# A change to a kernel

A Trainium2 kernel in raw Bass. Each change is traced through the code before it is run; then its result is given, and at the end why.

## The inputs

The reference program's inputs, by name, type and shape:

~~~text
x: float32 [4, 512, 256]
ctx_1024: float32 [4, 512, 256]
L0_xattn_Wq: float32 [256, 256]
L0_xattn_bq: float32 [256]
L0_xattn_Wk: float32 [256, 256]
L0_xattn_bk: float32 [256]
L0_xattn_Wv: float32 [256, 256]
L0_xattn_bv: float32 [256]
L0_xattn_Wo: float32 [256, 256]
L0_xattn_bo: float32 [256]
L0_ffn_gate_w: float32 [8, 256]
L0_ffn_gate_b: float32 [8]
L0_ffn_w0: float32 [8, 512, 256]
L0_ffn_b0: float32 [8, 512]
L0_ffn_w1: float32 [8, 512, 256]
L0_ffn_b1: float32 [8, 512]
L0_ffn_w2: float32 [8, 256, 512]
L0_ffn_b2: float32 [8, 256]
~~~

## The kernel

This version passes the check below. Parts that the changes do not touch are left out, as marked.

~~~python
from contextlib import ExitStack
import concourse.bass as bass
from concourse import mybir
P = 128
ALU = mybir.AluOpType
ACT = mybir.ActivationFunctionType
F32 = mybir.dt.float32
F32R = mybir.dt.float32r
BF16 = mybir.dt.bfloat16
I32 = mybir.dt.int32
U32 = mybir.dt.uint32
AX_X = mybir.AxisListType.X
B, L, D = 4, 512, 256
H, HD = 16, 16
E, FH = 8, 512
TOPK = 3
HALF = L // 2
DT = D // P
TILES = B * L // P
TPB = L // P
NPAIR = B * H
EPS = 1e-5
KINDS = 4
# ... lines 24 to 34 stand in the diff
C_TABS = C_INV + KINDS * 256
C_ID = 0
C_IND = C_ID + P
C_TRI = C_IND + 16
C_ONE = C_TRI + P
C_IOTA = C_ONE + P
C_PART = C_IOTA + P
C_THR = C_PART + 1
C_TILE = C_THR + TILES
C_ROW = C_TILE + TILES
C_END = C_ROW + 1
def build(nc, x, ctx_in, wqkvo, bqk, bvo, gate_w, gate_b, w_01, w_2, b_ffn, tabs, const, out):
    with ExitStack() as ctx:
        def sem(name):
            return ctx.enter_context(nc.semaphore(name))
        KB16 = TILES * D * 4
        AT_WH, AT_WL, AT_W2 = 0, E * W01 * 4, 2 * E * W01 * 4
        AT_C, AT_F = AT_WH + E * W01 * 2, AT_WH + E * W01 * 2 + KB16
# ... lines 53 to 59 stand in the diff
        AT_CST = AT_BHOT + RING * P * 4
        AT_SMALL = (AT_CST + C_END * 4 + 31) // 32 * 32
        base = (nc.sbuf_base + 31) // 32 * 32
        def at(name, offset, shape, dt=F32):
            return nc.alloc_sbuf_tensor_at(name, shape, dt, offset=base + offset)
        small_at = [AT_SMALL]
        def small(name, shape, dt=F32):
            t = at(name, small_at[0], shape, dt)
            n = 4
            for m in shape[1:]:
                n *= m
            small_at[0] += (n + 31) // 32 * 32
            return t
        wh = at("wh", AT_WH, [P, E * W01], F32R)
        wl = at("wl", AT_WL, [P, E * W01], F32R)
        w2 = at("w2", AT_W2, [P, E * W2])
        tab = at("tab", AT_TABS, [P, C_TABS])
        cst = at("cst", AT_CST, [P, C_END])
# ... lines 78 to 81 left out
        before = cst[:, C_TRI:C_ONE]
        ones = cst[:, C_ONE:C_IOTA]
        iota = cst[:, C_IOTA:C_PART]
        part_no = cst[:, C_PART:C_THR]
        thresholds = cst[:, C_THR:C_TILE]
        tile_no = cst[:, C_TILE:C_ROW]
        bias_row = cst[:, C_ROW:C_END]
        w_att = at("w_att", AT_WATT, [P, 4, DT, D])
        wq, wk, wv, wo = (w_att[:, n] for n in range(4))
        gw = small("gw", [P, DT, E])
        gb = small("gb", [P, E])
        qk_bias = small("qk_bias", [P, 2, DT])
        v_bias = at("v_bias", AT_RT, [1, D])
        o_bias = at("o_bias", AT_RT + 1024, [P, D])
        pt = at("pt", AT_RT + 2048, [P, KINDS, NPAIR])
        w_t = at("w_t", AT_RT + 3072, [P, 4, NPAIR])
# ... lines 98 to 104 stand in the diff
        buf_f = at("buf_f", AT_F, [P, TILES * D])
        buf_g = at("buf_g", AT_G, [P, TILES * D])
        HALF_E = DT * FH
        EARLY = 4
        raw_a = [at(f"raw_a{n}", AT_G + n * HALF_E * 4, [P, HALF_E])[:, :] for n in range(4)]
# ... lines 110 to 116 stand in the diff
        q_spec = [buf_d[:, n * 2048:n * 2048 + 1024].rearrange("p (c f) -> p c f", c=DT) for n in range(2)]
        k_spec = [buf_d[:, n * 2048 + 1024:n * 2048 + 2048].rearrange("p (c f) -> p c f", c=DT) for n in range(2)]
# ... lines 119 to 121 left out
        uv_c = buf_f[:, :].rearrange("p (b o c d) -> p b o c d", b=B, o=2, c=2)
# ... lines 123 to 132 left out
        c_mask = buf_d[0:NPAIR, 4 * W_:4 * W_ + L]
        c_w = buf_d[0:NPAIR, 5 * W_:5 * W_ + L]
        w_uv = buf_d[0:NPAIR, 6 * W_:6 * W_ + L]
        top8 = small("top8", [P, 8])
        top3 = small("top3", [P, 8])
        t_neg = small("t_neg", [P, 4])
        t_exp = small("t_exp", [P, 4])
        nyq = small("nyq", [P, DT])
        stats = small("stats", [P, TILES, 6])
        moments = small("moments", [P, TILES, 2])
# ... lines 143 to 187 stand in the diff
        s_bias = sem("s_bias")
        s_prod, s_heads, s_pt = sem("s_prod"), sem("s_heads"), sem("s_pt")
        s_corr, s_ceo = sem("s_corr"), sem("s_ceo")
        s_neg, s_exp, s_wuv = sem("s_neg"), sem("s_exp"), sem("s_wuv")
        s_wtr, s_wt, s_wsp, s_wse, s_wtab = sem("s_wtr"), sem("s_wt"), sem("s_wsp"), sem("s_wse"), sem("s_wtab")
        s_yre, s_yim, s_vb = sem("s_yre"), sem("s_yim"), sem("s_vb")
# ... lines 194 to 209 stand in the diff
            n = [0]
            def link(ins):
                n[0] += 1
                ins.then_inc(step, 1)
                eng.wait_ge(step, n[0])
            return link
        N_C, N_X, N_QK = DT * B, 2 * DT * B, 4 * DT * B
        FILLS = N_QK + 2 * B
        @block.sync
# ... lines 219 to 227 stand in the diff
                sp.dma_start(raw_a[n % 4], w_01[n // 2][:, (n % 2) * HALF_E:(n % 2 + 1) * HALF_E]).then_inc(
                    s_raw[n % 4], 16)
            sp.wait_ge(s_lo, 2 * EARLY)
            sp.dma_start(bias_raw[0:E, :], b_ffn).then_inc(s_fb, 16)
            sp.dma_start(bias_raw[32:32 + E, :], b_ffn).then_inc(s_fb, 16)
            for n in range(2 * EARLY, 2 * E):
                m = n - 2 * EARLY
                if m == 0:
# ... lines 236 to 250 stand in the diff
            def split_lo(n, raw):
# ... lines 252 to 258 stand in the diff
                nc.gpsimd.tensor_tensor(uv_c[:, b, 1], lo, hi, ALU.subtract).then_inc(s_uvc, 1)
            pool.wait_ge(s_small, 16 * 5)
            nc.gpsimd.tensor_scalar(qk_bias[:, :, :], qk_bias[:, :, :], float(L), None, ALU.mult).then_inc(s_bias, 1)
            nc.gpsimd.tensor_scalar(v_bias[:, :], v_bias[:, :], float(L), None, ALU.mult).then_inc(s_bias, 1)
            for n in range(2 * EARLY):
                split_lo(n, raw_a[n % 4])
            pool.wait_ge(s_xn, B)
            for t in range(TILES):
                nc.gpsimd.tensor_tensor(xs[:, t, :], xs[:, t, :], o_bias[:, :], ALU.add).then_inc(s_xbo, 1)
# ... lines 268 to 285 left out
            def z_second(b):
                for jt in range(DT):
# ... lines 288 to 290 left out
                    nc.gpsimd.tensor_tensor(zt[:, jt, b, HALF:L], z[:, 0:HALF], z[:, HALF:L],
                                            ALU.subtract).then_inc(s_zt2, 1)
# ... lines 293 to 300 left out
            for n in range(2 * EARLY, 2 * E):
                split_lo(n, raw_b[n % 2])
            def gather(i):
                nc.gpsimd.indirect_dma_start(
# ... lines 305 to 319 stand in the diff
                    pool.wait_ge(s_sc, 16 * i)
                nc.gpsimd.indirect_dma_start(
                    out=out_rows, out_offset=bass.IndirectOffsetOnAxis(idx[:, 1, i:i + 1], axis=0),
                    in_=yb[i % RING], in_offset=None, bounds_check=B * L - 1, oob_is_err=False,
                    compute_op=ALU.add).then_inc(s_sc, 16)
# ... lines 325 to 334 stand in the diff
            act.dma_start(gw[:, :, :], gate_w.rearrange("(c p) e -> p c e", p=P)).then_inc(s_small, 16)
            act.dma_start(gb[:, :], gate_b.broadcast_to([P, E])).then_inc(s_small, 16)
            def copy(o, i):
                return nc.scalar.activation(o, i, ACT.Copy)
            def split_hi(n, raw, ready, count):
                act.wait_ge(ready, count)
                copy(wh[:, n * HALF_E:(n + 1) * HALF_E], raw[:, :]).then_inc(s_hi, 1)
# ... lines 342 to 346 left out
            def norm(n, src, dst, done):
                b = n % B
                act.wait_ge(s_rstd, n + 1)
                for t in range(b * TPB, (b + 1) * TPB):
                    ins = nc.scalar.activation(dst[:, t, 0:D], src[:, t, :], ACT.Identity,
                                               scale=rstd[:, t:t + 1], bias=nmr[:, t:t + 1])
                ins.then_inc(done, 1)
            def evacuate(n):
                act.wait_ge(s_fill, n + 1)
                bank = ps[n % 4]
                if n < N_C:
                    dst = c_spec[:, n % DT, n // DT, :]
# ... lines 359 to 365 stand in the diff
                    if b == 0 and m == 0:
                        act.wait_ge(s_uvx, 2 * B)
# ... lines 368 to 373 left out
                copy(dst, bank[:, :]).then_inc(s_evac, 1)
# ... lines 375 to 392 left out
            copy(pt[:, :, :].rearrange("p k n -> p (k n)"), ps[4][:, 0:KINDS * NPAIR]).then_inc(s_pt, 1)
            act.wait_ge(s_corr, 1)
            nc.scalar.activation(c_eo, ps[5][0:NPAIR, :], ACT.Copy, scale=1.0 / HD).then_inc(s_ceo, 1)
# ... lines 396 to 398 left out
            nc.scalar.activation(c_exp, corr[:, 0:L], ACT.Exp, bias=t_neg[0:NPAIR, 0:1]).then_inc(s_exp, 1)
# ... lines 400 to 405 left out
            copy(w_t[:, :, :].rearrange("p c n -> p (c n)"), ps[6][:, 0:4 * NPAIR]).then_inc(s_wt, 1)
            act.wait_ge(s_wsp, 1)
            copy(w_spec[:, :, :].rearrange("p k n -> p (k n)"), ps[7][:, 0:KINDS * NPAIR]).then_inc(s_wse, 1)
            def z_out(b):
                for n in range(b * DT, (b + 1) * DT):
# ... lines 411 to 414 left out
                    copy(z_tmp[n % 4], ps[n % 4][:, :]).then_inc(s_zc, 1)
            def gate_out(b):
                for n in (2 * b, 2 * b + 1):
                    act.wait_ge(s_gt, n + 1)
                    if n == 0:
                        act.wait_ge(s_lo, 2 * EARLY)
                    if n >= 2:
                        act.wait_ge(s_lg, n - 1)
                    copy(gate_t[:, n % 2].rearrange("p c t -> p (c t)"), ps[n % 2][:, :]).then_inc(s_gtc, 1)
# ... lines 424 to 427 left out
            norm(B, xs, xn2, s_xn2)
            for b in range(1, B):
                root(B + b)
# ... lines 431 to 476 stand in the diff
                for n in range(RING):
                    step(i0 + n, n)
            for n in range(RING):
                step(BLOCKS - RING + n, n, ahead=RING - n)
        @block.vector
        def _(dve):
            link = chain(dve, v_step)
            tt, ts = nc.vector.tensor_tensor, nc.vector.tensor_scalar
            def ln_stats(b, src):
# ... lines 486 to 492 left out
                ts(var[:, c], moments[:, c, 1], EPS, None, ALU.add).then_inc(s_var, 1)
            def ln_scale(n):
# ... lines 495 to 498 left out
                link(tt(ltmp[:, c], rstd[:, c], rstd[:, c], ALU.mult))
                link(tt(ltmp[:, c], ltmp[:, c], var[:, c], ALU.mult))
                link(ts(ltmp[:, c], ltmp[:, c], -0.5, 1.5, ALU.mult, ALU.add))
                link(tt(rstd[:, c], rstd[:, c], ltmp[:, c], ALU.mult))
                nc.vector.scalar_tensor_tensor(out=nmr[:, c], in0=moments[:, c, 0], scalar=-1.0,
                                               in1=rstd[:, c], op0=ALU.mult, op1=ALU.mult).then_inc(s_rstd, 1)
            def uv(b):
                dve.wait_ge(s_xn, b + 1)
                lo, hi = xn[:, b * TPB:b * TPB + 2, :], xn[:, b * TPB + 2:b * TPB + 4, :]
# ... lines 508 to 513 stand in the diff
                if b:
                    ln_scale(b - 1)
                if b > 1:
                    uv(b - 2)
            ln_scale(B - 1)
            uv(B - 2)
            uv(B - 1)
# ... lines 521 to 552 left out
            ts(t_neg[0:NPAIR, 0:1], top8[0:NPAIR, 0:1], -1.0, None, ALU.mult).then_inc(s_neg, 1)
# ... lines 554 to 561 left out
            tt(w_uv[:, 0:HALF], c_w[:, 0:HALF], c_w[:, HALF:L], ALU.add).then_inc(s_wuv, 1)
            tt(w_uv[:, HALF:L], c_w[:, 0:HALF], c_w[:, HALF:L], ALU.subtract).then_inc(s_wuv, 1)
# ... lines 564 to 592 left out
            def z_first(b):
                for jt in range(DT):
# ... lines 595 to 597 left out
                    tt(zt[:, jt, b, 0:HALF], z[:, 0:HALF], z[:, HALF:L], ALU.add).then_inc(s_zt, 1)
            def residual(b):
                for m in range(2):
# ... lines 601 to 603 left out
                    tt(v, v, ps[4 + n % 4][:, :], ALU.add).then_inc(s_x1, 1)
                dve.wait_ge(s_x1, 2 * (b + 1))
# ... lines 606 to 626 left out
            for r in (0, 32):
                ins = nc.vector.tensor_copy(bias_hi[r:r + E, :], bias_raw[r:r + E, :])
# ... lines 629 to 634 stand in the diff
                return a.unsqueeze(2).broadcast_to([P, TILES, E])
            def over_t(a):
                return a.unsqueeze(1).broadcast_to([P, TILES, E])
            dve.wait_ge(s_lg, TILES // 2)
            link(tt(te(lg), te(ps[2][:, 0:TILES * E]), over_t(gb[:, :]), ALU.add))
            for src, mask, k in ((lg, m1, 0), (lg2, m2, 1)):
                link(nc.vector.tensor_reduce(r16[:, k, :], te(src), AX_X, ALU.max))
                link(tt(te(rtmp), te(src), over_e(r16[:, k, :]), ALU.is_equal))
                link(nc.vector.scalar_tensor_tensor(out=te(cand), in0=te(rtmp), scalar=-float(E),
                                                    in1=over_t(iota[:, 0:E]), op0=ALU.mult, op1=ALU.add))
                link(nc.vector.tensor_reduce(r16[:, 4 + k, :], te(cand), AX_X, ALU.min))
                link(tt(te(mask), te(cand), over_e(r16[:, 4 + k, :]), ALU.is_equal))
                if k == 0:
                    link(nc.vector.scalar_tensor_tensor(out=lg2, in0=mask, scalar=PAD, in1=lg,
                                                        op0=ALU.mult, op1=ALU.add))
            tt(r16[:, 2, :], r16[:, 1, :], r16[:, 0, :], ALU.subtract).then_inc(s_m12, 1)
            link(tt(rtmp, m1, m2, ALU.add))
            nc.vector.tensor_copy(cand, rtmp).then_inc(s_hot, 1)
            dve.wait_ge(s_rexp, 1)
# ... lines 654 to 664 stand in the diff
            link(nc.vector.tensor_copy(cum_a, ps[3][:, P:2 * P]))
            src, dst = cum_a, cum_b
            sh = 1
            while sh < TILES:
                w = sh * E
                nc.vector.tensor_copy(dst[:, 0:w], src[:, 0:w])
                link(tt(dst[:, w:], src[:, w:], src[:, 0:TILES * E - w], ALU.add))
# ... lines 672 to 693 left out
            nc.vector.tensor_copy(eb_i[:, :], eb[:, :]).then_inc(s_slot, 1)
            ts(e_hot[:, :], eb[:, :], bias_row, None, ALU.is_equal).then_inc(s_slot, 1)
            link(tt(rank, rank, src, ALU.add))
            link(tt(rank, rank, tot, ALU.subtract))
            link(nc.vector.scalar_tensor_tensor(out=te(rank), in0=over_t(r8[:, 3, :]), scalar=float(P),
                                                in1=te(rank), op0=ALU.mult, op1=ALU.add))
            for k, mask in enumerate((m1, m2)):
                link(tt(rtmp, mask, rank, ALU.mult))
                link(nc.vector.tensor_reduce(slot_f[:, k * TILES:(k + 1) * TILES], te(rtmp), AX_X, ALU.add))
            link(nc.vector.tensor_copy(slot_i[:, 0, :], slot_f[:, :]))
# ... lines 704 to 755 stand in the diff
            for n in range(RING):
                step(BLOCKS - RING + n, n, ahead=RING - n)
        @block.tensor
        def _(pe):
            mm = nc.tensor.matmul
            fills = [0]
            def fill_start():
                if fills[0] >= 4:
                    pe.wait_ge(s_evac, fills[0] - 3)
# ... lines 765 to 773 stand in the diff
                            for c in range(2):
# ... lines 775 to 783 stand in the diff
                    for jt in range(DT):
                        pe.wait_ge(s_prod, 2 * DT * b + DT * r + jt + 1)
                        for o in range(2):
                            k = 2 * o + r
                            dst = ps[4][:, k * NPAIR + b * H + jt * 8:k * NPAIR + b * H + jt * 8 + 8]
# ... lines 789 to 794 stand in the diff
                        bank = fill_start()
                        for dt in range(DT):
                            ins = mm(bank[:, :], w[:, dt, jt * P:(jt + 1) * P], spec[:, dt, b, :],
                                     start=(dt == 0), stop=(dt == DT - 1))
                        ins.then_inc(s_fill, 1)
                if b:
# ... lines 801 to 806 stand in the diff
                             start=(r == 0), stop=(r == 1))
            ins.then_inc(s_corr, 1)
            for b in range(B):
                for o in range(2):
                    bank = fill_start()
                    for r in range(2):
                        k = 2 * o + r
                        for dt in range(DT):
                            ins = mm(bank[:, r * 256:(r + 1) * 256], c_spec[:, dt, b, k * P:(k + 1) * P],
# ... lines 816 to 842 left out
            def out_proj(b):
                pe.wait_ge(s_zt, DT * (b + 1))
                pe.wait_ge(s_zt2, DT * (b + 1))
                for m in range(2):
# ... lines 847 to 849 left out
                    if n >= 4:
                        pe.wait_ge(s_x1, n - 3)
                    for t in range(2):
                        for jt in range(DT):
                            at = (2 * m + t) * P
# ... lines 855 to 871 left out
            for n in range(TILES // 2):
                pe.wait_ge(s_xn2, n // 2 + 1)
                if n >= 2:
                    pe.wait_ge(s_gtc, n - 1)
                for t in range(2):
                    for c in range(DT):
                        ins = nc.tensor.transpose(ps[n % 2][:, (t * DT + c) * P:(t * DT + c + 1) * P],
                                                  xn2[:, 2 * n + t, c * P:(c + 1) * P], ident)
                ins.then_inc(s_gt, 1)
                if n:
                    gate_rows(n - 1)
            gate_rows(TILES // 2 - 1)
# ... lines 884 to 896 stand in the diff
                    pe.wait_ge(s_xtc, i)
                for c in range(DT):
                    ins = nc.tensor.transpose(ps[4][:, c * P:(c + 1) * P], xg[n][:, c * P:(c + 1) * P], ident)
                ins.then_inc(s_xtp, 1)
            def hidden(half, n, bank, e, done):
                mm(bank[:, :], bhot[n][:, :], f_bias[:, half * FH:(half + 1) * FH], start=True, stop=False)
                for c in range(DT):
                    cols = bass.ds(e * W01 + (half * DT + c) * FH, FH)
                    mm(bank[:, :], xt_hi[:, c, :], wl[:, cols], start=False, stop=False)
                    mm(bank[:, :], xt_hi[:, c, :], wh[:, cols], start=False, stop=False)
                    ins = mm(bank[:, :], xt_lo[:, c, :], wh[:, cols], start=False, stop=(c == DT - 1))
                ins.then_inc(done, 1)
            def act_in(i, n):
                pe.wait_ge(s_act, i + 1)
# ... lines 911 to 924 stand in the diff
            def h1_part(i, n, e):
                pe.wait_ge(s_bh, i + 1)
                pe.wait_ge(s_xtc, i + 1)
                if not (isinstance(i, int) and i == 0):
                    pe.wait_ge(s_sil, i)
                hidden(1, n, ps[0], e, s_h1)
            def h0_part(i, n, e):
                if not (isinstance(i, int) and i == 0):
                    pe.wait_ge(s_act, i)
                hidden(0, n, ps[2], e, s_h0)
            def step(i, n, turn, ahead=RING):
                m, k = (n + 1) % RING, (n + 2) % RING
                if ahead > 1:
                    e = expert(i + 1)
                    h1_part(i + 1, m, e)
                act_in(i, n)
                if ahead > 1:
# ... lines 942 to 956 stand in the diff
                for n in range(RING):
                    step(i0 + n, n, i0 // RING)
            for n in range(RING):
                step(BLOCKS - RING + n, n, BLOCKS // RING - 1, ahead=RING - n)
_OUTS = [((B, L, D), "float32")]
def tables():
    import numpy as np
    c, tab = np.zeros((P, C_END)), np.zeros((P, C_TABS))
    f, t = np.arange(P), np.arange(HALF)
# ... lines 966 to 974 left out
    inv[0, 0] = 1.0 / L
    inv[1, 0] = alt / L
    tab[:, C_FWD:C_INV] = fwd.reshape(2, 2, P, 2 * P).transpose(2, 0, 1, 3).reshape(P, -1)
    tab[:, C_INV:C_TABS] = inv.transpose(1, 0, 2).reshape(P, -1)
    c[:, C_ID:C_IND] = np.eye(P)
    c[:, C_IND:C_IND + 8] = np.arange(P)[:, None] // HD == np.arange(8)[None]
    c[:, C_IND + 8:C_TRI] = -c[:, C_IND:C_IND + 8]
    c[:, C_TRI:C_ONE] = np.arange(P)[:, None] < np.arange(P)[None]
    c[:, C_ONE:C_IOTA] = 1
# ... lines 984 to 990 stand in the diff
def kernel(**inputs):
# ... lines 992 to 998 left out
    tabs, const = tables()
# ... lines 1000 to 1021 left out
~~~

## The check

Each version is built for the chip and then run in the instruction-level simulator with its race detector on. The run must end, and the outputs must be finite and agree with the reference within bounds. A version can fail by a data race, a semaphore race, a deadlock, NaN or inf, wrong values, a read of memory that it has not written, or a refusal by the build. The simulator fills memory that was never written with NaN and refuses most reads of bytes that still belong to an earlier tile.

## Change 1, to the kernel above

~~~diff
--- before.py
+++ after.py
@@ -24,11 +24,11 @@
 BLOCKS = (2 * B * L + E * (P - 1)) // P
 RING = 3
 BLOCKS_PAD = BLOCKS + 2
-ROW = D + E
 W01 = 2 * DT * FH
 W2 = (FH // P) * D
 BCOLS = 2 * FH + D
 FAR = 4096.0
+HOTS = 3
 PAD = -3.0e38
 C_FWD = 0
 C_INV = C_FWD + 4 * 256
@@ -53,7 +53,7 @@
         AT_D, AT_E = AT_WL + E * W01 * 2, AT_WL + E * W01 * 2 + KB16
         AT_XS, AT_G = AT_W2, AT_W2 + KB16
         AT_B = AT_W2 + E * W2 * 4
-        AT_TABS = AT_B + TILES * ROW * 4
+        AT_TABS = AT_B + TILES * D * 4
         AT_WATT = AT_TABS + C_TABS * 4
         AT_RT = AT_WATT + 4 * DT * D * 4
         AT_BHOT = AT_RT + 12 * TILES * E * 4
@@ -98,7 +98,7 @@
         w_spec = at("w_spec", AT_RT + 4096, [P, KINDS, NPAIR])
         w_re2 = at("w_re2", AT_RT + 5120, [P, 2, NPAIR])
         xs = at("xs", AT_XS, [P, TILES, D])
-        buf_b = at("buf_b", AT_B, [P, TILES * ROW])
+        buf_b = at("buf_b", AT_B, [P, TILES * D])
         buf_c = at("buf_c", AT_C, [P, TILES * D])
         buf_d = at("buf_d", AT_D, [P, TILES * D])
         buf_e = at("buf_e", AT_E, [P, TILES * D])
@@ -110,7 +110,7 @@
         raw_b = [at(f"raw_b{n}", AT_WATT + n * HALF_E * 4, [P, HALF_E])[:, :] for n in range(2)]
         xn = buf_b[:, 0:TILES * D].rearrange("p (t d) -> p t d", d=D)
         v_spec = buf_b[:, 0:B * KINDS * D].rearrange("p (b k j) -> p b k j", b=B, k=KINDS)
-        xn2 = buf_b[:, :].rearrange("p (t r) -> p t r", r=ROW)
+        xn2 = xn
         cs = buf_c[:, :].rearrange("p (t d) -> p t d", d=D)
         x_spec = buf_c[:, :].rearrange("p (c b f) -> p c b f", c=DT, b=B)
         uv_x = buf_d[:, :].rearrange("p (b o c d) -> p b o c d", b=B, o=2, c=2)
@@ -143,45 +143,52 @@
         ln = small("ln", [P, 5, TILES])
         var, sd, rstd, nmr, ltmp = (ln[:, n] for n in range(5))
         warm = small("warm", [P, 1])
-        rt = at("rt", AT_RT, [P, 12, TILES * E])
+        rt = at("rt", AT_RT, [P, 10, TILES * E])
         lg, lg2, m1, m2, cum_a, cum_b, tot, rank, rtmp, cand = (rt[:, n] for n in range(10))
-        r16 = small("r16", [P, 8, TILES])
+        r16 = small("r16", [P, 9, TILES])
         r8 = small("r8", [P, 6, E])
         nbt = small("nbt", [P, E * TILES])
         slot_f = small("slot_f", [P, 2 * TILES])
         slot_i = small("slot_i", [P, 3, 2 * TILES], I32)
-        slot_b = small("slot_b", [P, 2, 2 * TILES])
-        pos_hot = buf_g[:, 0:2 * TILES * P // 2].bitcast(BF16).rearrange("p (n s) -> p n s", s=P)
-        blk_hot = buf_g[:, TILES * P:TILES * P + 2 * TILES * 3 * BLOCKS // 2].bitcast(BF16).rearrange(
-            "p (n v s) -> p n v s", v=3, s=BLOCKS)
-        eb_t = buf_g[:, 0:BLOCKS_PAD * E]
+        slot_b = small("slot_b", [P, 2, 2 * TILES], BF16)
+        iota_b = small("iota_b", [P, P], BF16)
+        tile_b = small("tile_b", [P, TILES], BF16)
+        g_part = small("g_part", [P, HOTS, 2 * TILES], BF16)
+        g_rest = small("g_rest", [P, 2 * TILES])
+        NS = 2 * TILES
+        hots = at("hots", AT_B, [P, NS * (P + HOTS * BLOCKS)], BF16)
+        pos_hot = hots[:, 0:NS * P].rearrange("p (n s) -> p n s", s=P)
+        blk_hot = hots[:, NS * P:].rearrange("p (v n s) -> p v n s", v=HOTS, s=BLOCKS)
+        eb_t = buf_g[:, 2560:2560 + BLOCKS_PAD * E]
         eb = small("eb", [P, BLOCKS_PAD])
         eb_i = small("eb_i", [P, BLOCKS_PAD], I32)
         e_hot = small("e_hot", [P, BLOCKS_PAD])
         idx_f = small("idx_f", [P, 3, BLOCKS])
+        slot_gate = small("slot_gate", [P, BLOCKS_PAD])
         idx = small("idx", [P, 2, BLOCKS_PAD], I32)
         gate_t = buf_g[:, 0:1024].rearrange("p (n c t) -> p n c t", n=2, c=DT * 2)
         bias_raw = buf_g[0:64, 1024:1024 + BCOLS]
         bias_hi = at("bias_hi", AT_G + 4 * (1024 + BCOLS), [64, BCOLS], F32R)
         gate_w_of = [small(f"gate_w_of{n}", [P, 1]) for n in range(RING)]
-        ring = at("ring", AT_B, [P, RING * (FH + D + ROW) + FH])
-        sil = [ring[:, n * FH:(n + 1) * FH] for n in range(RING)]
-        act_t = ring[:, RING * FH:(RING + 1) * FH].rearrange("p (c t) -> p c t", c=FH // P)
-        YB_AT = (RING + 1) * FH
-        yb = [ring[:, YB_AT + n * D:YB_AT + (n + 1) * D] for n in range(RING)]
-        XG_AT = YB_AT + RING * D
-        xg = [ring[:, XG_AT + n * ROW:XG_AT + (n + 1) * ROW] for n in range(RING)]
+        sil = [at(f"sil{n}", AT_B + n * FH * 4, [P, FH])[:, :] for n in range(RING)]
+        act_hi = at("act_hi", AT_B + RING * FH * 4, [P, FH // P, P], F32R)
+        act_lo = at("act_lo", AT_B + (RING + 1) * FH * 4, [P, FH // P, P], F32R)
+        w2_hi = at("w2_hi", AT_B + (RING + 2) * FH * 4, [P, W2], F32R)
+        w2_lo = at("w2_lo", AT_RT, [P, W2], F32R)
+        xg = [at(f"xg{n}", AT_WATT + n * D * 4, [P, D])[:, :] for n in range(RING)]
+        yb = [at(f"yb{n}", AT_WATT + (RING + n) * D * 4, [P, D])[:, :] for n in range(RING)]
         xt_hi = at("xt_hi", AT_TABS, [P, DT, P], F32R)
         xt_lo = at("xt_lo", AT_TABS + D * 4, [P, DT, P], F32R)
         f_bias = at("f_bias", AT_TABS + 2 * D * 4, [P, BCOLS], F32R)
         bhot = [at(f"bhot{n}", AT_BHOT + n * P * 4, [P, P], F32R) for n in range(RING)]
-        xn2_dram = nc.dram_tensor("xn2_dram", [B * L, ROW], F32).ap()
+        xn2_dram = nc.dram_tensor("xn2_dram", [B * L, D], F32).ap()
         out_rows = out.rearrange("b l d -> (b l) d")
         ps = [ctx.enter_context(nc.psum_tensor(f"ps{n}", [P, 512], F32)) for n in range(8)]
+        s_fwd, s_inv = sem("s_fwd"), sem("s_inv")
         s_cst, s_watt, s_small, s_fb = sem("s_cst"), sem("s_watt"), sem("s_small"), sem("s_fb")
         s_x = [sem(f"s_xin{b}") for b in range(B)]
         s_c = [sem(f"s_cin{b}") for b in range(B)]
-        s_uvc, s_uvx = sem("s_uvc"), sem("s_uvx")
+        s_uvc0, s_uvc, s_uvx = sem("s_uvc0"), sem("s_uvc"), sem("s_uvx")
         s_xn, s_xbo = sem("s_xn"), sem("s_xbo")
         s_var, s_sd = sem("s_var"), sem("s_sd")
         s_fill, s_evac = sem("s_fill"), sem("s_evac")
@@ -194,16 +201,18 @@
         s_z, s_zc, s_zt, s_o, s_x1 = sem("s_z"), sem("s_zc"), sem("s_zt"), sem("s_o"), sem("s_x1")
         s_xn2, s_gt, s_gtc, s_lg = sem("s_xn2"), sem("s_gt"), sem("s_gtc"), sem("s_lg")
         s_m12, s_rexp, s_hot, s_rank = sem("s_m12"), sem("s_rexp"), sem("s_hot"), sem("s_rank")
-        s_wcol, s_rowd, s_outd = sem("s_wcol"), sem("s_rowd"), sem("s_outd")
+        s_rowd, s_outd = sem("s_rowd"), sem("s_outd")
         s_slot, s_idxp, s_idx = sem("s_slot"), sem("s_idxp"), sem("s_idx")
+        s_gparts, s_gp, s_gs = sem("s_gparts"), sem("s_gp"), sem("s_gs")
         v_step, p_step = sem("v_step"), sem("p_step")
         s_raw = [sem(f"s_raw{n}") for n in range(6)]
-        s_hi, s_lo, s_w2, s_xth, s_gate = sem("s_hi"), sem("s_lo"), sem("s_w2"), sem("s_xth"), sem("s_gate")
+        s_hi, s_lo, s_w2, s_xth = sem("s_hi"), sem("s_lo"), sem("s_w2"), sem("s_xth")
         s_rstd, s_warm, s_used, s_zt2 = sem("s_rstd"), sem("s_warm"), sem("s_used"), sem("s_zt2")
         s_xg = [sem(f"s_xg{n}") for n in range(RING)]
         s_xtp, s_xtc, s_bh = sem("s_xtp"), sem("s_xtc"), sem("s_bh")
         s_h1, s_h0, s_sil, s_act = sem("s_h1"), sem("s_h0"), sem("s_sil"), sem("s_act")
-        s_atp, s_atc, s_yp, s_yb = sem("s_atp"), sem("s_atc"), sem("s_yp"), sem("s_yb")
+        s_w2h, s_w2l, s_atp, s_ath, s_atl = sem("s_w2h"), sem("s_w2l"), sem("s_atp"), sem("s_ath"), sem("s_atl")
+        s_yp, s_yb = sem("s_yp"), sem("s_yb")
         s_sc = sem("s_sc")
         block = ctx.enter_context(nc.Block())
         def chain(eng, step):
@@ -219,9 +228,15 @@
         def _(sp):
             cv = ctx_in.rearrange("b (a p) d -> b p a d", p=P)
             xv = x.rearrange("b (a p) d -> b p a d", p=P)
-            for b in range(B):
-                sp.dma_start(cs[:, b * TPB:(b + 1) * TPB, :], cv[b]).then_inc(s_c[b], 16)
-                sp.dma_start(xs[:, b * TPB:(b + 1) * TPB, :], xv[b]).then_inc(s_x[b], 16)
+            for b in range(B + 1):
+                if b < B:
+                    sp.dma_start(cs[:, b * TPB:(b + 1) * TPB, :], cv[b]).then_inc(s_c[b], 16)
+                if b:
+                    sp.dma_start(xs[:, (b - 1) * TPB:b * TPB, :], xv[b - 1]).then_inc(s_x[b - 1], 16)
+            sp.dma_start(w_att[:, :, :, :].rearrange("p n c j -> p n (c j)"),
+                         wqkvo.rearrange("n p m -> p n m")).then_inc(s_watt, 16)
+            sp.dma_start(cst[:, :], const).then_inc(s_cst, 16)
+            sp.dma_start(tab[:, C_INV:C_TABS], tabs[:, C_INV:C_TABS]).then_inc(s_inv, 16)
             for n in range(2 * EARLY):
                 if n >= 4:
                     sp.wait_ge(s_lo, n - 3)
@@ -236,15 +251,18 @@
                     sp.wait_ge(s_o, TILES // 2)
                 if m == 2:
                     ov = out.rearrange("b (a p) d -> b p a d", p=P)
-                    for b in range(B):
-                        sp.wait_ge(s_x1, 2 * (b + 1))
-                        sp.dma_start(ov[b], xs[:, b * TPB:(b + 1) * TPB, :]).then_inc(s_outd, 16)
+                    nv = xn2_dram.rearrange("(b a p) d -> b p a d", b=B, p=P)
+                    for b in range(B + 1):
+                        if b < B:
+                            sp.wait_ge(s_x1, 2 * (b + 1))
+                            sp.dma_start(ov[b], xs[:, b * TPB:(b + 1) * TPB, :]).then_inc(s_outd, 16)
+                        if b:
+                            sp.wait_ge(s_xn2, b)
+                            sp.dma_start(nv[b - 1], xn2[:, (b - 1) * TPB:b * TPB, :]).then_inc(s_rowd, 16)
                 if m >= 2:
                     sp.wait_ge(s_lo, n - 1)
                 sp.dma_start(raw_b[m % 2], w_01[n // 2][:, (n % 2) * HALF_E:(n % 2 + 1) * HALF_E]).then_inc(
                     s_raw[4 + m % 2], 16)
-            sp.wait_ge(s_wcol, 1)
-            sp.dma_start(xn2_dram.rearrange("(t p) r -> p t r", p=P), xn2).then_inc(s_rowd, 16)
         @block.gpsimd
         def _(pool):
             link = chain(pool, p_step)
@@ -252,7 +270,7 @@
                 pool.wait_ge(s_hi, n + 1)
                 c = slice(n * HALF_E, (n + 1) * HALF_E)
                 nc.gpsimd.tensor_tensor(wl[:, c], raw[:, :], wh[:, c].bitcast(F32), ALU.subtract).then_inc(s_lo, 1)
-            for b in range(B):
+            for b in range(1, B):
                 pool.wait_ge(s_c[b], 16)
                 lo, hi = cs[:, b * TPB:b * TPB + 2, :], cs[:, b * TPB + 2:b * TPB + 4, :]
                 nc.gpsimd.tensor_tensor(uv_c[:, b, 0], lo, hi, ALU.add).then_inc(s_uvc, 1)
@@ -305,15 +323,17 @@
                     out=xg[i % RING], out_offset=None, in_=xn2_dram,
                     in_offset=bass.IndirectOffsetOnAxis(idx[:, 0, i:i + 1], axis=0)).then_inc(s_xg[i % RING], 16)
             pool.wait_ge(s_idx, 1)
-            pool.wait_ge(s_rowd, 16)
+            pool.wait_ge(s_rowd, 16 * B)
+            pool.wait_ge(s_lo, 2 * E)
             for i in range(RING):
                 gather(i)
-            pool.wait_ge(s_gate, 1)
+            pool.wait_ge(s_xtp, 1)
             gather(RING)
             pool.wait_ge(s_outd, 16 * B)
+            pool.wait_ge(s_idx, 2)
             for i in range(BLOCKS):
                 if i + RING + 1 < BLOCKS:
-                    pool.wait_ge(s_gate, i + 2)
+                    pool.wait_ge(s_xtp, i + 2)
                     gather(i + RING + 1)
                 pool.wait_ge(s_yb, i + 1)
                 if i:
@@ -325,10 +345,7 @@
             pool.wait_ge(s_sc, 16 * BLOCKS)
         @block.scalar
         def _(act):
-            act.dma_start(tab[:, :], tabs).then_inc(s_cst, 16)
-            act.dma_start(cst[:, :], const).then_inc(s_cst, 16)
-            act.dma_start(w_att[:, :, :, :].rearrange("p n c j -> p n (c j)"),
-                          wqkvo.rearrange("n p m -> p n m")).then_inc(s_watt, 16)
+            act.dma_start(tab[:, 0:C_INV], tabs[:, 0:C_INV]).then_inc(s_fwd, 16)
             act.dma_start(qk_bias[:, :, :].rearrange("p n c -> p (n c)"), bqk).then_inc(s_small, 16)
             act.dma_start(v_bias[:, :], bvo[0:1, :]).then_inc(s_small, 16)
             act.dma_start(o_bias[:, :], bvo[1:2, :].broadcast_to([P, D])).then_inc(s_small, 16)
@@ -359,7 +376,8 @@
                 elif n < N_X:
                     m = n - N_C
                     if m == 0:
-                        act.wait_ge(s_uvc, 2 * B)
+                        act.wait_ge(s_uvc0, 2)
+                        act.wait_ge(s_uvc, 2 * (B - 1))
                     dst = x_spec[:, m % DT, m // DT, :]
                 elif n < N_QK:
                     b, m = divmod(n - N_X, 2 * DT)
@@ -431,46 +449,61 @@
                 if b > 1:
                     gate_out(b - 2)
                 norm(B + b, xs, xn2, s_xn2)
+            def late_hi(n):
+                split_hi(n, raw_b[n % 2], s_raw[4 + n % 2], 16 * ((n - 2 * EARLY) // 2 + 1))
+            late_hi(2 * EARLY)
             gate_out(B - 2)
+            late_hi(2 * EARLY + 1)
             gate_out(B - 1)
+            late_hi(2 * EARLY + 2)
+            act.wait_ge(s_outd, 16 * B)
+            act.dma_start(w2[:, 0:E * W2 // 2].rearrange("p (e w) -> p e w", w=W2),
+                          w_2[0:E // 2].rearrange("e p w -> p e w")).then_inc(s_w2, 16)
+            late_hi(2 * EARLY + 3)
             warm_up(ACT.Exp, 3)
             act.wait_ge(s_m12, 1)
             nc.scalar.activation(r16[:, 3, :], r16[:, 2, :], ACT.Exp).then_inc(s_rexp, 1)
             warm_up(ACT.Silu, 4)
-            for n in range(2 * EARLY, 2 * E):
-                split_hi(n, raw_b[n % 2], s_raw[4 + n % 2], 16 * ((n - 2 * EARLY) // 2 + 1))
-            def xt_out(i, n):
-                e = act.value_load(eb_i[0:1, bass.ds(i, 1)], min_val=0, max_val=E - 1)
+            for n in range(2 * EARLY + 4, 2 * E):
+                late_hi(n)
+            act.wait_ge(s_slot, 2)
+            act.dma_start(w2[:, E * W2 // 2:].rearrange("p (e w) -> p e w", w=W2),
+                          w_2[E // 2:E].rearrange("e p w -> p e w")).then_inc(s_w2, 16)
+            def xt_out(i):
                 act.wait_ge(s_xtp, i + 1)
                 copy(xt_hi[:, :, :].rearrange("p c t -> p (c t)"), ps[4][:, 0:D]).then_inc(s_xth, 1)
-                if not (isinstance(i, int) and i < RING):
-                    act.wait_ge(s_yb, i - RING + 1)
-                copy(gate_w_of[n][:, :], xg[n][:, bass.ds(D + e, 1)]).then_inc(s_gate, 1)
+            def w2_high(i):
+                e = act.value_load(eb_i[0:1, bass.ds(i, 1)], min_val=0, max_val=E - 1)
+                if not (isinstance(i, int) and i == 0):
+                    act.wait_ge(s_yp, i)
+                copy(w2_hi[:, :], w2[:, bass.ds(e * W2, W2)]).then_inc(s_w2h, 1)
             def silu(i, n):
                 act.wait_ge(s_h1, i + 1)
                 nc.scalar.activation(sil[n], ps[0][:, :], ACT.Silu).then_inc(s_sil, 1)
+            def act_high(i):
+                act.wait_ge(s_atp, i + 1)
+                copy(act_hi[:, :, :].rearrange("p c t -> p (c t)"), ps[5][:, :]).then_inc(s_ath, 1)
             def y_out(i, n):
                 act.wait_ge(s_yp, i + 1)
-                act.wait_ge(s_gate, i + 1)
-                nc.scalar.activation(yb[n], ps[6][:, 0:D], ACT.Copy, scale=gate_w_of[n][:, :]).then_inc(s_yb, 1)
-            act.wait_ge(s_outd, 16 * B)
-            act.dma_start(w2[:, 0:E * W2 // 2].rearrange("p (e w) -> p e w", w=W2),
-                          w_2[0:E // 2].rearrange("e p w -> p e w")).then_inc(s_w2, 16)
-            act.wait_ge(s_idxp, 1)
-            act.dma_start(w2[:, E * W2 // 2:].rearrange("p (e w) -> p e w", w=W2),
-                          w_2[E // 2:E].rearrange("e p w -> p e w")).then_inc(s_w2, 16)
-            act.wait_ge(s_slot, 2)
-            xt_out(0, 0)
+                nc.scalar.activation(yb[n], ps[6][:, 0:D], ACT.Copy,
+                                     scale=slot_gate[:, bass.ds(i, 1)]).then_inc(s_yb, 1)
+            xt_out(0)
+            act.wait_ge(s_gs, 1)
             silu(0, 0)
-            xt_out(1, 1)
+            act.wait_ge(s_w2, 32)
+            w2_high(0)
+            xt_out(1)
             def step(i, n, ahead=RING, reused=True):
                 if ahead > 1:
                     silu(i + 1, (n + 1) % RING)
+                act_high(i)
                 if ahead > 2:
-                    xt_out(i + 2, (n + 2) % RING)
+                    xt_out(i + 2)
                 if reused:
                     act.wait_ge(s_sc, 16 * (i + 1 - RING))
                 y_out(i, n)
+                if ahead > 1:
+                    w2_high(i + 1)
             for n in range(RING):
                 step(n, n, reused=False)
             with act.Fori(RING, BLOCKS - RING, RING) as i0:
@@ -508,6 +541,9 @@
                 tt(uv_x[:, b, 0], lo, hi, ALU.add).then_inc(s_uvx, 1)
                 tt(uv_x[:, b, 1], lo, hi, ALU.subtract).then_inc(s_uvx, 1)
             nc.vector.memset(warm[:, :], 0.0).then_inc(s_warm, 1)
+            dve.wait_ge(s_c[0], 16)
+            tt(uv_c[:, 0, 0], cs[:, 0:2, :], cs[:, 2:4, :], ALU.add).then_inc(s_uvc0, 1)
+            tt(uv_c[:, 0, 1], cs[:, 0:2, :], cs[:, 2:4, :], ALU.subtract).then_inc(s_uvc0, 1)
             for b in range(B):
                 dve.wait_ge(s_x[b], 16)
                 ln_stats(b, xs)
@@ -629,6 +665,26 @@
             link(ins)
             nc.vector.tensor_copy(f_bias[0:E, :], bias_hi[0:E, :])
             link(tt(f_bias[32:32 + E, :], bias_raw[32:32 + E, :], bias_hi[32:32 + E, :].bitcast(F32), ALU.subtract))
+            def bias_hot(i, n):
+                ts(bhot[n][:, :], ones, e_hot[:, bass.ds(i, 1)], None, ALU.mult).then_inc(s_bh, 1)
+            def xt_low(i):
+                dve.wait_ge(s_xth, i + 1)
+                tt(xt_lo[:, :, :].rearrange("p c t -> p (c t)"), ps[4][:, 0:D],
+                   xt_hi[:, :, :].rearrange("p c t -> p (c t)").bitcast(F32), ALU.subtract).then_inc(s_xtc, 1)
+            def gate(i, n):
+                dve.wait_ge(s_sil, i + 1)
+                dve.wait_ge(s_h0, i + 1)
+                tt(sil[n], sil[n], ps[2][:, :], ALU.mult).then_inc(s_act, 1)
+            def w2_low(i):
+                e = dve.value_load(eb_i[0:1, bass.ds(i, 1)], min_val=0, max_val=E - 1)
+                dve.wait_ge(s_w2h, i + 1)
+                tt(w2_lo[:, :], w2[:, bass.ds(e * W2, W2)], w2_hi[:, :].bitcast(F32), ALU.subtract).then_inc(s_w2l, 1)
+            def act_low(i):
+                dve.wait_ge(s_ath, i + 1)
+                tt(act_lo[:, :, :].rearrange("p c t -> p (c t)"), ps[5][:, :],
+                   act_hi[:, :, :].rearrange("p c t -> p (c t)").bitcast(F32), ALU.subtract).then_inc(s_atl, 1)
+            nc.vector.tensor_copy(iota_b[:, :], iota)
+            nc.vector.tensor_copy(tile_b[:, :], tile_no)
             def te(a):
                 return a.rearrange("p (t e) -> p t e", e=E)
             def over_e(a):
@@ -654,11 +710,6 @@
             link(ts(r16[:, 4, :], r16[:, 3, :], 1.0, None, ALU.add))
             link(nc.vector.reciprocal(r16[:, 5, :], r16[:, 4, :]))
             link(tt(r16[:, 6, :], r16[:, 3, :], r16[:, 5, :], ALU.mult))
-            tt(te(cum_a), te(m1), over_e(r16[:, 5, :]), ALU.mult)
-            link(tt(te(cum_b), te(m2), over_e(r16[:, 6, :]), ALU.mult))
-            dve.wait_ge(s_xn2, B)
-            tt(xn2[:, :, D:ROW], te(cum_a), te(cum_b), ALU.add).then_inc(s_wcol, 1)
-            dve.wait_ge(s_wcol, 1)
             dve.wait_ge(s_rank, 1)
             nc.vector.tensor_copy(rank, ps[3][:, 0:P])
             nc.vector.tensor_copy(tot, ps[3][:, P:2 * P])
@@ -704,52 +755,53 @@
             nc.vector.tensor_single_scalar(slot_i[:, 1, :], slot_i[:, 0, :], 7, ALU.arith_shift_right)
             link(nc.vector.tensor_single_scalar(slot_i[:, 2, :], slot_i[:, 0, :], P - 1, ALU.bitwise_and))
             link(nc.vector.tensor_copy(slot_b[:, :, :], slot_i[:, 1:3, :]))
-            NS = 2 * TILES
-            link(tt(blk_hot[:, :, 0, :], slot_b[:, 0, :].unsqueeze(2).broadcast_to([P, NS, BLOCKS]),
-                    iota[:, 0:BLOCKS].unsqueeze(1).broadcast_to([P, NS, BLOCKS]), ALU.is_equal))
-            ts(blk_hot[:, :, 1, :], blk_hot[:, :, 0, :], part_no, None, ALU.mult)
+            dve.wait_ge(s_rowd, 16 * B)
+            hot = blk_hot[:, 2]
+            link(tt(hot, slot_b[:, 0, :].unsqueeze(2).broadcast_to([P, NS, BLOCKS]),
+                    iota_b[:, 0:BLOCKS].unsqueeze(1).broadcast_to([P, NS, BLOCKS]), ALU.is_equal))
+            ts(blk_hot[:, 0], hot, part_no, None, ALU.mult)
             for k in range(2):
                 sl = slice(k * TILES, (k + 1) * TILES)
-                tt(blk_hot[:, sl, 2, :], blk_hot[:, sl, 0, :],
-                   tile_no.unsqueeze(2).broadcast_to([P, TILES, BLOCKS]), ALU.mult)
-            for k in range(2):
-                sl = slice(k * TILES, (k + 1) * TILES)
+                tt(blk_hot[:, 1, sl], hot[:, sl],
+                   tile_b[:, :].unsqueeze(2).broadcast_to([P, TILES, BLOCKS]), ALU.mult)
                 tt(pos_hot[:, sl, :], slot_b[:, 1, sl].unsqueeze(2).broadcast_to([P, TILES, P]),
-                   iota.unsqueeze(1).broadcast_to([P, TILES, P]), ALU.is_equal).then_inc(s_slot, 1)
+                   iota_b[:, :].unsqueeze(1).broadcast_to([P, TILES, P]), ALU.is_equal).then_inc(s_slot, 1)
             nc.vector.memset(idx[:, :, BLOCKS:BLOCKS_PAD], 0)
+            nc.vector.memset(slot_gate[:, BLOCKS:BLOCKS_PAD], 0)
+            link(nc.vector.tensor_copy(g_part[:, 0, :], r16[:, 5:7, :].rearrange("p k t -> p (k t)")))
+            link(tt(g_rest[:, :], r16[:, 5:7, :].rearrange("p k t -> p (k t)"), g_part[:, 0, :], ALU.subtract))
+            link(nc.vector.tensor_copy(g_part[:, 1, :], g_rest[:, :]))
+            link(tt(g_rest[:, :], g_rest[:, :], g_part[:, 1, :], ALU.subtract))
+            link(nc.vector.tensor_copy(g_part[:, 2, :], g_rest[:, :]))
             dve.wait_ge(s_idxp, 1)
-            link(nc.vector.tensor_copy(idx_f[:, :, :].rearrange("p v s -> p (v s)"), ps[3][:, 0:3 * BLOCKS]))
-            link(nc.vector.scalar_tensor_tensor(out=idx_f[:, 1, :], in0=idx_f[:, 2, :], scalar=float(P),
-                                                in1=idx_f[:, 1, :], op0=ALU.mult, op1=ALU.add))
-            nc.vector.tensor_copy(idx[:, 0, 0:BLOCKS], idx_f[:, 1, :])
-            link(ts(idx_f[:, 0, :], idx_f[:, 0, :], -FAR, FAR, ALU.mult, ALU.add))
-            link(tt(idx_f[:, 1, :], idx_f[:, 1, :], idx_f[:, 0, :], ALU.add))
-            nc.vector.tensor_copy(idx[:, 1, 0:BLOCKS], idx_f[:, 1, :]).then_inc(s_idx, 1)
-            def bias_hot(i, n):
-                ts(bhot[n][:, :], ones, e_hot[:, bass.ds(i, 1)], None, ALU.mult).then_inc(s_bh, 1)
-            def xt_low(i):
-                dve.wait_ge(s_xth, i + 1)
-                tt(xt_lo[:, :, :].rearrange("p c t -> p (c t)"), ps[4][:, 0:D],
-                   xt_hi[:, :, :].rearrange("p c t -> p (c t)").bitcast(F32), ALU.subtract).then_inc(s_xtc, 1)
-            def gate(i, n):
-                dve.wait_ge(s_sil, i + 1)
-                dve.wait_ge(s_h0, i + 1)
-                tt(sil[n], sil[n], ps[2][:, :], ALU.mult).then_inc(s_act, 1)
-            def act_out(i, n):
-                dve.wait_ge(s_atp, i + 1)
-                nc.vector.tensor_copy(act_t.rearrange("p c t -> p (c t)"), ps[5][:, :]).then_inc(s_atc, 1)
+            ts(idx_f[:, 0, :], ps[3][:, BLOCKS:2 * BLOCKS], float(P), -float(P), ALU.mult, ALU.add)
+            link(nc.vector.tensor_copy(idx_f[:, 2, :], ps[3][:, 0:BLOCKS]))
+            link(tt(idx_f[:, 0, :], idx_f[:, 0, :], idx_f[:, 2, :], ALU.add))
+            ts(idx[:, 0, 0:BLOCKS], idx_f[:, 0, :], 0.0, None, ALU.max).then_inc(s_idx, 1)
+            link(ts(idx_f[:, 1, :], idx_f[:, 0, :], 0.0, FAR, ALU.is_lt, ALU.mult))
+            tt(idx[:, 1, 0:BLOCKS], idx_f[:, 1, :], idx_f[:, 0, :], ALU.add).then_inc(s_idx, 1)
+            for v in range(HOTS):
+                tt(blk_hot[:, v], hot, g_part[:, v, :].unsqueeze(2).broadcast_to([P, NS, BLOCKS]),
+                   ALU.mult).then_inc(s_gparts, 1)
             bias_hot(0, 0)
             xt_low(0)
+            bias_hot(1, 1)
+            dve.wait_ge(s_gp, 1)
+            nc.vector.tensor_reduce(slot_gate[:, 0:BLOCKS],
+                                    ps[3][:, 0:HOTS * BLOCKS].rearrange("p (v s) -> p s v", v=HOTS),
+                                    AX_X, ALU.add).then_inc(s_gs, 1)
             gate(0, 0)
-            bias_hot(1, 1)
+            w2_low(0)
             xt_low(1)
             def step(i, n, ahead=RING):
-                act_out(i, n)
+                act_low(i)
                 if ahead > 1:
                     gate(i + 1, (n + 1) % RING)
                 if ahead > 2:
                     bias_hot(i + 2, (n + 2) % RING)
                     xt_low(i + 2)
+                if ahead > 1:
+                    w2_low(i + 1)
             with dve.Fori(0, BLOCKS - RING, RING) as i0:
                 for n in range(RING):
                     step(i0 + n, n)
@@ -765,9 +817,12 @@
                 bank = ps[fills[0] % 4]
                 fills[0] += 1
                 return bank
-            def spectra(uv, ready):
+            def spectra(uv, ready, first_apart):
                 for b in range(B):
-                    pe.wait_ge(ready, 2 * (b + 1))
+                    if first_apart and b == 0:
+                        pe.wait_ge(s_uvc0, 2)
+                    else:
+                        pe.wait_ge(ready, 2 * (b if first_apart else b + 1))
                     for dt in range(DT):
                         bank = fill_start()
                         for o in range(2):
@@ -775,9 +830,9 @@
                                 ins = mm(bank[:, o * 256:(o + 1) * 256], uv[:, b, o, c, dt * P:(dt + 1) * P],
                                          fwd[:, o, c, :], start=(c == 0), stop=(c == 1))
                         ins.then_inc(s_fill, 1)
-            pe.wait_ge(s_cst, 32)
-            spectra(uv_c, s_uvc)
-            spectra(uv_x, s_uvx)
+            pe.wait_ge(s_fwd, 16)
+            spectra(uv_c, s_uvc, True)
+            spectra(uv_x, s_uvx, False)
             pe.wait_ge(s_watt, 16)
             def heads(b):
                 for r in range(2):
@@ -789,6 +844,7 @@
                             ins = mm(dst, prod[b % 2][:, jt, k, :], head_sum[:, 0:8], start=True, stop=True)
                 ins.then_inc(s_heads, 1)
             pe.wait_ge(s_evac, N_X)
+            pe.wait_ge(s_cst, 16)
             for b in range(B):
                 for w, spec in ((wk, c_spec), (wq, x_spec)):
                     for jt in range(DT):
@@ -801,6 +857,7 @@
                     heads(b - 1)
             heads(B - 1)
             pe.wait_ge(s_pt, 1)
+            pe.wait_ge(s_inv, 16)
             for o in range(2):
                 for r in range(2):
                     ins = mm(ps[5][0:NPAIR, o * 256:(o + 1) * 256], pt[:, 2 * o + r, :], inv[:, 2 * o + r, :],
@@ -884,13 +941,18 @@
             pe.wait_ge(s_hot, 1)
             mm(ps[3][:, 0:P], before, cand, start=True, stop=True)
             mm(ps[3][:, P:2 * P], ones, cand, start=True, stop=True).then_inc(s_rank, 1)
-            NS = 2 * TILES
             for n in range(NS):
                 if n % TILES == 0:
                     pe.wait_ge(s_slot, 3 + n // TILES)
-                ins = mm(ps[3][:, 0:3 * BLOCKS], pos_hot[:, n, :], blk_hot[:, n].rearrange("p v s -> p (v s)"),
+                ins = mm(ps[3][:, 0:2 * BLOCKS], pos_hot[:, n, :], blk_hot[:, 0:2, n, :],
                          start=(n == 0), stop=(n == NS - 1))
             ins.then_inc(s_idxp, 1)
+            def slot_gates():
+                pe.wait_ge(s_gparts, HOTS)
+                for n in range(NS):
+                    ins = mm(ps[3][:, 0:HOTS * BLOCKS], pos_hot[:, n, :], blk_hot[:, :, n, :],
+                             start=(n == 0), stop=(n == NS - 1))
+                ins.then_inc(s_gp, 1)
             def xt_in(i, n, rows):
                 pe.wait_ge(s_xg[n], rows)
                 if not (isinstance(i, int) and i == 0):
@@ -911,14 +973,17 @@
                 for c in range(FH // P):
                     ins = nc.tensor.transpose(ps[5][:, c * P:(c + 1) * P], sil[n][:, c * P:(c + 1) * P], ident)
                 ins.then_inc(s_atp, 1)
-            def y_in(i, n, e):
+            def y_in(i, n):
                 if not (isinstance(i, int) and i == 0):
                     pe.wait_ge(s_yb, i)
                 mm(ps[6][:, 0:D], bhot[n][:, :], f_bias[:, 2 * FH:BCOLS], start=True, stop=False)
-                pe.wait_ge(s_atc, i + 1)
+                pe.wait_ge(s_atl, i + 1)
+                pe.wait_ge(s_w2l, i + 1)
                 for c in range(FH // P):
-                    ins = mm(ps[6][:, 0:D], act_t[:, c, :], w2[:, bass.ds(e * W2 + c * D, D)],
-                             start=False, stop=(c == FH // P - 1))
+                    cols = slice(c * D, (c + 1) * D)
+                    mm(ps[6][:, 0:D], act_hi[:, c, :], w2_lo[:, cols], start=False, stop=False)
+                    mm(ps[6][:, 0:D], act_hi[:, c, :], w2_hi[:, cols], start=False, stop=False)
+                    ins = mm(ps[6][:, 0:D], act_lo[:, c, :], w2_hi[:, cols], start=False, stop=(c == FH // P - 1))
                 ins.then_inc(s_yp, 1)
             def expert(i):
                 return pe.value_load(eb_i[0:1, bass.ds(i, 1)], min_val=0, max_val=E - 1)
@@ -942,15 +1007,15 @@
                     h0_part(i + 1, m, e)
                 if ahead > 2:
                     xt_in(i + 2, k, 16 * (turn + (2 if n + 2 >= RING else 1)))
-                y_in(i, n, expert(i))
-            pe.wait_ge(s_lo, 2 * E)
+                y_in(i, n)
             pe.wait_ge(s_slot, 2)
             xt_in(0, 0, 16)
+            slot_gates()
+            pe.wait_ge(s_lo, 2 * E)
             e = expert(0)
             h1_part(0, 0, e)
             h0_part(0, 0, e)
             xt_in(1, 1, 16)
-            pe.wait_ge(s_w2, 32)
             for n in range(RING):
                 step(n, n, 0)
             with pe.Fori(RING, BLOCKS - RING, RING) as i0:
@@ -984,7 +1049,7 @@
     c[:, C_IOTA:C_PART] = np.arange(P)[None]
     c[:, C_PART] = np.arange(P)
     c[:, C_THR:C_TILE] = np.arange(TILES)[None] * P
-    c[:, C_TILE:C_ROW] = np.arange(TILES)[None]
+    c[:, C_TILE:C_ROW] = np.arange(TILES)[None] + 1
     c[:, C_ROW] = -1
     c[0:E, C_ROW] = c[32:32 + E, C_ROW] = np.arange(E)
     return tab.astype(np.float32), c.astype(np.float32)
~~~

### Trace

1. The diff, in order.
   - Constants: `ROW` goes and `HOTS = 3` arrives. `AT_TABS` moves down as `buf_b` shrinks to TILES*D. `xn2 = xn`.
   - Buffers: `rt` has 10 rows and `r16` has 9. New smalls are `iota_b`, `tile_b`, `g_part`, `g_rest`, `slot_gate`. `hots` lies on AT_B; `eb_t` moves to word 2560 of `buf_g`.
   - Ring: `sil`, `act_hi`, `act_lo`, `w2_hi` on AT_B; `w2_lo` on AT_RT; `xg`, `yb` on AT_WATT.
   - Semaphores: new `s_fwd`, `s_inv`, `s_uvc0`, `s_gparts`, `s_gp`, `s_gs`, `s_w2h`, `s_w2l`, `s_ath`, `s_atl`; `s_wcol`, `s_gate`, `s_atc` go.
   - Sync: loads reordered; `xn2_dram` stored per batch.
   - Pool: `uv_c` starts at b=1; gathers wait on `s_xtp`; `s_idx` reaches 2.
   - Scalar: `late_hi` interleaved, w2 loads moved, `w2_high`, `act_high`.
   - Vector: `uv_c` for b=0, bf16 one-hots, the index formula, gate parts, `w2_low`, `act_low`.
   - Tensor: `slot_gates` into ps[3], and split matmuls into ps[6]. `tile_no` gains 1.

2. Sizes. BLOCKS = 5112//128 = 39, BLOCKS_PAD = 41, NS = 32. `hots` is 32*(128+117)*2 = 15680 bytes inside 16384. `w2_hi` spans 10240 to 14336 of AT_B. `w2_lo` takes 4096 bytes of the 6144 at AT_RT. `xg` and `yb` take 6144 of 8192. All fit their regions.

3. Does the total fit? AT_B = 163840, AT_TABS = 180224, AT_WATT = 188416, AT_RT = 196608, AT_BHOT = 202752, AT_CST = 204288, AT_SMALL = 206560. Printed smalls:
   - `gw` to `nyq`: 64+32+32+5*32 = 288; `stats`, `moments`, `ln`, `warm`: 384+128+320+32, giving 1152.
   - `r16`, `r8`, `nbt`, `slot_f`, `slot_i`, `slot_b`: 576+192+512+128+384+256, giving 3200.
   - `iota_b`, `tile_b`, `g_part`, `g_rest`: 512+64+384+128, giving 4288.
   - `eb`, `eb_i`, `e_hot`: 576; `idx_f` 480; `slot_gate` 192; `idx` 352; `gate_w_of` 96, giving 5984.

   The end is 212544 plus `base`. The Trainium skill's SBUF page gives about 208 KiB usable, about 212,800 bytes, so about 300 remain. The old end was 207072+4640 = 211712, so growth is 832. The values of `nc.sbuf_base` and any small in left-out lines are unseen, so this stays a narrow risk and not a finding.

4. Input loads. `fwd` is covered by `pe.wait_ge(s_fwd, 16)`, `inv` by `s_inv`, and `head_sum` by `pe.wait_ge(s_cst, 16)`. Vector reads of `iota` and `part_no` follow results of Tensor work issued behind that wait. A left-out wait for 32 on `s_cst` would hang, but none is printed. `uv_c` for b=0 has `s_c[0]` and `s_uvc0`. Pool brings `s_uvc` to 6; Tensor waits 2, 4, 6 and Scalar waits `2 * (B - 1)` = 6 before `x_spec` overwrites `cs`.

5. Can earlier `late_hi` writes hit live data? wh pieces 8 to 15 cover AT_C and AT_F. `raw_b` for m=0 is loaded after `sp.wait_ge(s_o, TILES // 2)`, after all output projections, and `split_hi` waits for that load. `residual` reads PSUM and `xs`, which lie elsewhere. No printed live reader remains.

6. Cycle test: SP at m=2 waits for `s_xn2` up to 4. Scalar finishes `norm(B + 3)` before its first `late_hi`, so it needs no `raw_b` load for that. Then n=10 needs `s_lo` 9, from Pool after `s_hi` 9, given by `late_hi(8)`. This advances. The w2 load over `xs` waits `s_outd` 64. Does that also cover Scalar's own norm reads? `late_hi(10)` waited for a load that SP issued after `s_xn2` 4, so yes.

7. The second w2 half covers `buf_g` and follows `s_slot` 2. `eb_t` at words 2560 to 2888 overlaps `bias_hi`, but `f_bias` was linked before on the same engine. The one-hots no longer live there, so dropping the `s_idxp` wait is sound.

8. `hots` over `xn2`: `dve.wait_ge(s_rowd, 16 * B)` covers the stores, and `s_lg` covers the transposes. The `v_spec` slice of batch b is now exactly tiles 4b to 4b+3, so the new stride reaches no other batch.

9. Index values. Block up to 38, position up to 127 and tile+1 up to 16 are exact in bf16. The matmul gives part and tile+1; 128*(tile+1)-128+part is the token. An empty slot gives -128: the gather uses max 0, and the scatter gets -128+4096 = 3968, above the bound 2047, hence skipped. `s_idx` 1 follows row 0 and 2 follows row 1; Pool waits for 2 before scattering.

10. Gate parts. `hot` is blk_hot[:, 2]; v=0 and v=1 read it before v=2 overwrites it in place. The earlier readers of v=0 and v=1 ended at `s_idxp`. Three linked bf16 residues hold the fp32 gate. ps[3] is rewritten after `s_gparts` 3, which follows Vector's index reads; the reduce waits `s_gp`. One token maps to each slot, so the sum is its gate.

11. The operand `blk_hot[:, 0:2, n, :]` is [P,2,39] against a flat output of 78 columns. The element counts agree (78, then 117, both under 512), and bf16 pairs with bf16. Whether the builder wants equal ranks is not stated, so a small refusal risk remains.

12. Ring startup. xt_in(0) needs gather 0, behind `s_idx` 1, `s_rowd` 64 and `s_lo` 16. `slot_gates` needs `s_gparts`, which Vector gives without waiting for the ring. Vector's `xt_low(0)` needs Scalar's `xt_out(0)`, which precedes Scalar's `s_gs` wait. Then `s_gp`, `s_gs`, `silu(0)`, `w2_high(0)`, `xt_out(1)` proceed in that order. All AT_B ring writes follow `s_gs`, hence the last read of `hots`.

13. Middle trip i=10. `act_high` waits `s_atp` 11; TensorE's page says matmuls complete in program order, so `y_in(9)` has finished with `act_hi`. `act_low` follows `s_ath` 11. `act_in(11)` overwrites ps[5] after `y_in(10)` waited `s_atl` 11. `w2_high(11)` waits `s_yp` 11, which follows `s_w2l` 11, so `w2_hi` and `w2_lo` are free. `bias_hot(12)` replaces slot 0, last used by `y_in(9)`.

14. `xg` is now read only by the transposes; `gather(i + RING + 1)` at i=10 fills slot 2 after `s_xtp` 12, block 11 transposed. `yb` in `raw_b` bytes follows Tensor's `s_lo` 16. In the tail at i=36, 37, 38, `ahead` is 3, 2, 1, so `w2_high` and `w2_low` stop together at 38. No cycle appears.

15. Weighing. No race, starvation or wrong value follows from the printed lines. The riskiest new access is the overlay of `sil` and `w2_hi` on `hots`, closed by `act.wait_ge(s_gs, 1)`. The remaining doubts are the margin of about 300 bytes and the unequal-rank matmul operand. The forecast is a pass.

Verdict before the run: it passes the check (chance of passing: 75 in 100).

### Result

The version passed the check.

## Why change 1 passed

A near version failed with a data race:

~~~text
RaceCondition: Single-core race (core 0)
WRITE(xg0_115) without proper synchronization with prior op READ(raw_b0_75) which is Pool instruction #76, but this WRITE is only synchronized with Pool instructions through #75. The current op is SDMA packets on SWDGE queue 0 (qPoolDynamic) engines 0,1,2,3,4,5,6,7,8,9,10,11,12,13,14,15 (#0 on engine 0).
Prior Instruction I-300 :  PL TensorTensor wait:S[s_hi]>=15 out=[dt.float32r@wl_50_set+14336:[[16384, 128], [1, 1024]]] in=[dt.float32@raw_b0_75_set:[[1024, 128], [1, 1024]], dt.float32@wh_49_set+14336:[[16384, 128], [1, 1024]]] op=AluOpType.subtract  update:S[s_lo]++1
[cut]
~~~

From that version to this one:

~~~diff
--- before.py
+++ after.py
@@ -325,4 +325,5 @@
             pool.wait_ge(s_idx, 1)
             pool.wait_ge(s_rowd, 16 * B)
+            pool.wait_ge(s_lo, 2 * E)
             for i in range(RING):
                 gather(i)
@@ -330,4 +331,5 @@
             gather(RING)
             pool.wait_ge(s_outd, 16 * B)
+            pool.wait_ge(s_idx, 2)
             for i in range(BLOCKS):
                 if i + RING + 1 < BLOCKS:
@@ -665,6 +667,4 @@
             link(tt(f_bias[32:32 + E, :], bias_raw[32:32 + E, :], bias_hi[32:32 + E, :].bitcast(F32), ALU.subtract))
             def bias_hot(i, n):
-                if not (isinstance(i, int) and i < RING):
-                    dve.wait_ge(s_yp, i - RING + 1)
                 ts(bhot[n][:, :], ones, e_hot[:, bass.ds(i, 1)], None, ALU.mult).then_inc(s_bh, 1)
             def xt_low(i):
~~~

The place that could most easily have broken is the new `xg`, which starts at AT_WATT. Its three tiles take 3 × 1024 = 3072 bytes, all inside `raw_b0` (4096 bytes at the same address). Pool's own `split_lo` reads `raw_b0` last for n = 14, and the gathers that write `xg` follow on the same queue.

Queue order does not order those bytes: the gather's data moves on the DMA engines. The passing code holds it with `pool.wait_ge(s_lo, 2 * E)`. Sixteen pieces raise `s_lo` to 16 on completion, so every raw read has ended before `gather(0)`.

The near version lacks that line. Its message names the pair: WRITE(xg0) against READ(raw_b0) by the `subtract` waiting `s_hi>=15`, which is n = 14, Pool #76, with synchronization only through #75. The other two hunks do not touch this pair.

The rule comes from the message; the Trainium skill's GPSIMD page agrees that an instruction's completion gates what waits on its semaphore and does not hold back the next Pool instruction.

Before the change `xg` lay on AT_B, away from `raw_b`, so the gathers needed no such wait.

The trace in hindsight. The forecast was right. Step 12 came nearest, listing `s_lo` 16 among the conditions of gather 0, but as a startup dependency. Step 14 named the overlap only for `yb` and credited Tensor's wait; the same overlap under `xg`, and Pool's own wait that closes it, were not spelled out. Step 15 ranked the `hots` overlay first.

The recount agrees: 206560 + 5984 = 212544, about 300 below the roughly 212,800 usable.

Step 3 rested on the unseen `nc.sbuf_base` and possible left-out smalls, step 4 on unseen waits. The pass settles that the build accepts the space and step 11's operand `blk_hot[:, 0:2, n, :]`; it settles nothing about the chip.

To carry over. When a change moves a DMA's destination onto a buffer that the issuing engine itself still reads, look for a wait on that engine's own completion semaphore, counted to the last read, or a wait from which that completion follows, or an explicit drain, before the first DMA.
